# A change to a kernel

A Trainium2 kernel in Tile for eight cores. Each change is traced through the code before it is run; then its result is given, and at the end why.

## The inputs

From the reference program:

~~~python
kernel_name = 'mk_adj_preln_d4_adj_r2_61312c'
~~~

The reference program's inputs, by name, type and shape, before any split over the cores:

~~~text
x: bfloat16 [8, 1024, 256]
adj: bfloat16 [8, 1024, 1024]
nodemask: bfloat16 [8, 1024]
L0_gnn_Wqk: bfloat16 [256, 512]
L0_gnn_Wv: bfloat16 [256, 256]
L1_gnn_Wq: bfloat16 [256, 256]
L1_gnn_bq: bfloat16 [256]
L1_gnn_Wk: bfloat16 [256, 256]
L1_gnn_bk: bfloat16 [256]
L1_gnn_Wv: bfloat16 [256, 256]
L1_gnn_bv: bfloat16 [256]
L1_gnn_Wo: bfloat16 [256, 256]
L1_gnn_bo: bfloat16 [256]
L2_gnn_W1: bfloat16 [512, 256]
L2_gnn_b1: bfloat16 [512]
L2_gnn_gamma: bfloat16 [512]
L2_gnn_beta: bfloat16 [512]
L2_gnn_W2: bfloat16 [256, 512]
L2_gnn_b2: bfloat16 [256]
L3_gnn_Wq_w: bfloat16 [256, 256]
L3_gnn_Wq_b: bfloat16 [256]
L3_gnn_Wk_w: bfloat16 [256, 256]
L3_gnn_Wk_b: bfloat16 [256]
L3_gnn_Wv_w: bfloat16 [256, 256]
L3_gnn_Wv_b: bfloat16 [256]
~~~

## The kernel

This version passes the check below.

~~~python
from concourse import bass, mybir
from concourse.masks import make_identity
from concourse.replica_groups import get_cc_xor_peer_info
BF = mybir.dt.bfloat16
F32 = mybir.dt.float32
ALU = mybir.AluOpType
ACT = mybir.ActivationFunctionType
AX = mybir.AxisListType
ET = mybir.EngineType
N = 1024
D = 256
P = 128
T = N // P
H = 8
HD = D // H
L1_SCALE = 2.0 * HD ** -0.5
NEG = -3.0e38
EPS = 1e-5
LAG = 8
def input_shard_spec():
    b = ("core_a", "core_b", "hbm")
    return {"x": (b, None, None), "adj": (b, None, None), "nodemask": (b, None)}
def kernel(tc, ins, outs):
    nc = tc.nc
    with (
        tc.sbuf_pool(name="const", bufs=1) as cp,
        tc.sbuf_pool(name="work", bufs=3) as wp,
        tc.sbuf_pool(name="att", bufs=4) as ap_,
        tc.psum_pool(name="psS", bufs=2) as psS,
        tc.psum_pool(name="psB", bufs=4) as psB,
        tc.manual_schedule(engines={ET.PE, ET.Activation, ET.DVE, ET.Pool, ET.SP}),
    ):
        build(tc, nc, ins, outs[0], cp, wp, ap_, psS, psB)
def build(tc, nc, ins, out, cp, wp, ap_, psS, psB):
    x_in, adj_in, mask_in = ins["x"], ins["adj"], ins["nodemask"]
    V, S, G_, PE, SP = nc.vector, nc.scalar, nc.gpsimd, nc.tensor, nc.sync
    def ps_small(shape, dtype=F32):
        return psB.tile(shape, dtype, name="b")
    S.preload_act_table_set("natural_log_exp_and_others")
    xb = cp.tile([P, T, D], BF, name="xb", tag="t_xb_qT")
    xpm = cp.tile([P, T, D], BF, name="xpm", tag="t_xpm_h2")
    adjT = cp.tile([P, T, N], BF, name="adjT")
    adj = cp.tile([P, T, N], BF, name="adj", tag="t_adj_ev")
    wqkT = cp.tile([P, 4, D], BF, name="wqkT", tag="t_wqk_W1")
    w0 = cp.tile([P, 2, 2 * D], BF, name="w0", tag="t_w0_W2")
    adj_rows = adj_in[0].rearrange("(p t) k -> t p k", t=T)
    xb_src = x_in[0].rearrange("(t p) d -> p t d", p=P)
    SP.dma_start(out=xb[:, 0:4, :], in_=xb_src[:, 0:4, :])
    S.dma_start(out=xb[:, 4:8, :], in_=xb_src[:, 4:8, :])
    for t in range(T):
        SP.dma_start_transpose(out=adjT[:, :, t * P:(t + 1) * P], in_=adj_rows[t])
        if t == 0:
            SP.dma_start_transpose(out=wqkT[:], in_=ins["L0_gnn_Wqk"][:, :])
    S.dma_start(out=w0[:, :, D:2 * D], in_=ins["L0_gnn_Wv"][:, :].rearrange("(a p) o -> p a o", p=P))
    S.dma_start(out=xpm[:], in_=x_in[0].rearrange("(p t) d -> p t d", t=T))
    def wT(name, rows, cols, tag=None):
        t = cp.tile([P, cols // P, rows], BF, name=name + "T", tag=tag or name + "T")
        SP.dma_start_transpose(out=t[:], in_=ins[name][:, :])
        return t
    WkT = wT("L1_gnn_Wk", D, D)
    WqT = wT("L1_gnn_Wq", D, D)
    adj_pm = adj_in[0].rearrange("(p t) k -> p t k", t=T)
    SP.dma_start(out=adj[:, 0:2, :], in_=adj_pm[:, 0:2, :])
    WvT = wT("L1_gnn_Wv", D, D)
    SP.dma_start(out=adj[:, 2:8, :], in_=adj_pm[:, 2:8, :])
    WoT = wT("L1_gnn_Wo", D, D)
    vec = cp.tile([30, P], BF, name="vec")
    r = 0
    for v, n in [
        (mask_in, 8), (ins["L1_gnn_bq"], 2), (ins["L1_gnn_bk"], 2), (ins["L1_gnn_bv"], 2),
        (ins["L2_gnn_b1"], 4), (ins["L2_gnn_gamma"], 4), (ins["L2_gnn_beta"], 4),
        (ins["L3_gnn_Wq_b"], 2), (ins["L3_gnn_Wk_b"], 2),
    ]:
        src = v[0, :] if len(v.shape) == 2 else v[:]
        G_.dma_start(out=vec[r:r + n, :], in_=src.rearrange("(r p) -> r p", p=P))
        r += n
    mpm = cp.tile([P, T], BF, name="mpm")
    G_.dma_start(out=mpm[:], in_=mask_in[0].rearrange("(p t) -> p t", t=T))
    ident = cp.tile([P, P], BF, name="ident")
    make_identity(nc, ident[:])
    identf = cp.tile([P, P], F32, name="identf")
    make_identity(nc, identf[:])
    ones_row = cp.tile([1, P], F32, name="ones_row")
    G_.memset(ones_row[:], 1.0)
    ones_mat = cp.tile([P, P], F32, name="ones_mat")
    G_.memset(ones_mat[:], 1.0)
    mean_mat = cp.tile([P, P], BF, name="mean_mat")
    G_.memset(mean_mat[:], 1.0 / 512)
    neghalf = cp.tile([P, 1], F32, name="neghalf")
    G_.memset(neghalf[:], -0.5)
    epsc = cp.tile([P, 1], F32, name="epsc")
    G_.memset(epsc[:], EPS)
    hmask = cp.tile([P, 4], F32, name="hmask")
    G_.memset(hmask[:], 0.0)
    for j in range(4):
        G_.memset(hmask[32 * j:32 * j + 32, j:j + 1], 1.0)
    def bc_load(name):
        t = cp.tile([P, D], BF, name=name + "_bc")
        G_.dma_start(out=t[:], in_=ins[name][:].partition_broadcast(P))
        return t
    bo_bc, b2_bc, bv3_bc = bc_load("L1_gnn_bo"), bc_load("L2_gnn_b2"), bc_load("L3_gnn_Wv_b")
    qTz = cp.tile([P, H, N], BF, name="qTz", tag="t_qTz_ev")
    G_.memset(qTz[:, :, 512:1024], 0.0)
    def rstd(dst, var, scale=1.0):
        S.activation(dst, var, ACT.Ln, bias=epsc[:], scale=scale)
        S.activation(dst, dst, ACT.Exp, scale=-0.5)
    def tr_pair(xn, hT, t, slots, eng="s"):
        ps = ps_small([P, 2, 2 * P], BF)
        for k in range(2):
            for a in range(2):
                PE.transpose(ps[:, a, k * P:(k + 1) * P], xn[:, t + k, a * P:(a + 1) * P], ident[:])
        if not slots:
            S.activation(hT[:, :, t * P:(t + 2) * P], ps[:], ACT.Relu)
            return
        for a in range(2):
            o = hT[:, a, :].rearrange("p (q t) -> p t q", t=T)[:, t:t + 2, :]
            i = ps[:, a, :].rearrange("p (t q) -> p t q", t=2)
            if eng == "v":
                V.tensor_copy(o, i)
            else:
                S.copy(o, i)
    def stats_all(ts, src, mv):
        prev = None
        for t in ts:
            st = wp.tile([P, 6], F32, name="bnst")
            V.bn_stats(st[:], src(t))
            if prev is not None:
                V.bn_aggr(mv[:, prev[0], :], prev[1][:])
            prev = (t, st)
        V.bn_aggr(mv[:, prev[0], :], prev[1][:])
    def relu_ln(dst, src, mv, rs, nm, t):
        G_.tensor_scalar(nm[:, t:t + 1], mv[:, t, 0:1], rs[:, t:t + 1], -1.0, ALU.mult, ALU.mult)
        S.activation(dst, src, ACT.Relu, bias=nm[:, t:t + 1], scale=rs[:, t:t + 1])
    mv0 = cp.tile([P, T, 2], F32, name="mv0")
    rs0 = cp.tile([P, T], F32, name="rs0")
    xn0 = cp.tile([P, T, D], BF, name="xn0", tag="t_xn")
    hm = cp.tile([P, T, D], BF, name="hm", tag="t_hm_z2")
    h0T = cp.tile([P, 2, N], BF, name="h0T", tag="t_hT")
    for g in range(2):
        stats_all(range(4 * g, 4 * g + 4), lambda t: xb[:, t, :], mv0)
        rstd(rs0[:, 4 * g:4 * g + 4], mv0[:, 4 * g:4 * g + 4, 1])
    vps = ps_small([P, 30], BF)
    PE.transpose(vps[:], vec[:], ident[0:30, 0:30])
    vT = cp.tile([P, 30], F32, name="vT")
    V.tensor_copy(vT[:], vps[:])
    maskT, bqT, bkT, bvT = vT[:, 0:8], vT[:, 8:10], vT[:, 10:12], vT[:, 12:14]
    b1T, gamT, betT = vT[:, 14:18], vT[:, 18:22], vT[:, 22:26]
    b3qT, b3kT = vT[:, 26:28], vT[:, 28:30]
    for t in range(T + 1):
        if t < T:
            V.tensor_scalar(
                xn0[:, t, :], xb[:, t, :], mv0[:, t, 0:1], rs0[:, t:t + 1], ALU.subtract, ALU.mult
            )
        if t:
            V.tensor_scalar(hm[:, t - 1, :], xn0[:, t - 1, :], 0.0, maskT[:, t - 1:t], ALU.max, ALU.mult)
    for t in (0, 2):
        tr_pair(xn0, h0T, t, False)
    for a in range(2):
        ps = ps_small([P, D])
        for tb in range(2):
            PE.matmul(
                ps[:], wqkT[:, tb, a * P:(a + 1) * P], wqkT[:, 2 + tb, :], start=tb == 0, stop=tb == 1
            )
        S.copy(w0[:, a, 0:D], ps[:])
    for t in (4, 6):
        tr_pair(xn0, h0T, t, False)
    HT = cp.tile([P, T, N], BF, name="HT", tag="t_HT_wt3")
    HB = cp.tile([P, T, N], BF, name="HB", tag="t_HB_rr")
    x = cp.tile([P, T, D], F32, name="x")
    wl = cp.tile([P, T], F32, name="wl")
    be = cp.tile([P, T], F32, name="be")
    h0T_s = h0T[:].rearrange("p a (q t) -> p a t q", t=T)
    qts = {}
    def qv_mm(t):
        ps = ps_small([P, 2 * D])
        for a in range(2):
            PE.matmul(ps[:], h0T_s[:, a, t, :], w0[:, a, :], start=a == 0, stop=a == 1)
        qts[t] = wp.tile([P, D], F32, name="qt", bufs=2)
        S.copy(qts[t][:], ps[:, 0:D])
        S.copy(x[:, t, :], ps[:, D:2 * D])
    qv_mm(0)
    for t in range(T):
        ps = ps_small([P, D])
        for j in range(T):
            PE.matmul(ps[:], adjT[:, j, t * P:(t + 1) * P], hm[:, j, :], start=j == 0, stop=j == T - 1)
        if t + 1 < T:
            qv_mm(t + 1)
        junk = wp.tile([P, D], BF, name="junk", bufs=2)
        V.tensor_tensor_reduce(
            out=junk[:], in0=ps[:], in1=qts[t][:], scale=1.0 / 16, scalar=0.0,
            op0=ALU.mult, op1=ALU.add, accum_out=wl[:, t:t + 1],
        )
        for e in ([2 * t, 2 * t + 1] if t < 4 else []):
            V.tensor_scalar(
                HT[:, e, :], adjT[:, e, :], 0.0, 0.0, ALU.not_equal, ALU.add, accum_out=be[:, e:e + 1]
            )
        if t == 4:
            V.tensor_scalar_max(be[:], be[:], 1.0)
            V.reciprocal(be[:], be[:])
        for e in ([2 * t - 8, 2 * t - 7] if 4 <= t < 7 else []):
            V.tensor_scalar_mul(HB[:, e, :], HT[:, e, :], be[:, e:e + 1])
    V.tensor_mul(wl[:], wl[:], mpm[:])
    wmx = cp.tile([P, 1], F32, name="wmx")
    V.reduce_max(wmx[:], wl[:], axis=AX.X)
    ps = ps_small([1, P])
    PE.transpose(ps[:], wmx[:], identf[:])
    gmx = cp.tile([1, 1], F32, name="gmx")
    V.tensor_reduce(gmx[:], ps[:], axis=AX.X, op=ALU.max, negate=True)
    psm = ps_small([P, 1])
    PE.matmul(psm[:], ones_row[:], gmx[:], start=True, stop=True)
    ngm = cp.tile([P, 1], F32, name="ngm")
    V.tensor_copy(ngm[:], psm[:])
    for e in (6, 7):
        V.tensor_scalar_mul(HB[:, e, :], HT[:, e, :], be[:, e:e + 1])
    we = cp.tile([P, T], F32, name="we")
    wes = cp.tile([P, 1], F32, name="wes")
    S.activation(we[:], wl[:], ACT.Exp, bias=ngm[:], scale=1.0, accum_out=wes[:])
    psz = ps_small([P, 1])
    PE.matmul(psz[:], ones_mat[:], wes[:], start=True, stop=True)
    rz0 = cp.tile([P, 1], F32, name="rz0")
    V.reciprocal(rz0[:], psz[:])
    sm = cp.tile([P, T], F32, name="sm")
    V.tensor_scalar_mul(sm[:], we[:], rz0[:])
    Gm = cp.tile([P, T, N], BF, name="Gm")
    def g_work():
        for m in range(T):
            c0 = m * P
            while c0 < N:
                w = min(512, N - c0)
                ps = ps_small([P, w])
                for e in range(T):
                    PE.matmul(
                        ps[:], HT[:, e, m * P:(m + 1) * P], HB[:, e, c0:c0 + w], start=e == 0, stop=e == T - 1
                    )
                    if e == T - 1:
                        S.copy(Gm[:, m, c0:c0 + w], ps[:])
                        c0 += w
                        if c0 == N and m < T - 1:
                            SP.dma_start_transpose(
                                out=Gm[:, m + 1:T, m * P:(m + 1) * P], in_=Gm[:, m, (m + 1) * P:N]
                            )
                    yield
    gw = g_work()
    hn1 = cp.tile([P, T, D], BF, name="hn1", tag="t_xn")
    h1T = cp.tile([P, 2, N], BF, name="h1T", tag="t_hT")
    mv1 = cp.tile([P, T, 2], F32, name="mv1")
    rs1 = cp.tile([P, T], F32, name="rs1")
    nm1 = cp.tile([P, T], F32, name="nm1")
    for t in range(0, T, 2):
        sts = []
        for k in (t, t + 1):
            V.scalar_tensor_tensor(x[:, k, :], x[:, k, :], sm[:, k:k + 1], xpm[:, k, :], ALU.mult, ALU.add)
        for k in (t, t + 1):
            sts.append(wp.tile([P, 6], F32, name="bnst"))
            V.bn_stats(sts[-1][:], x[:, k, :])
        for k in (t, t + 1):
            V.bn_aggr(mv1[:, k, :], sts[k - t][:])
        rstd(rs1[:, t:t + 2], mv1[:, t:t + 2, 1])
        for k in (t, t + 1):
            relu_ln(hn1[:, k, :], x[:, k, :], mv1, rs1, nm1, k)
        for _ in range(4):
            next(gw)
        tr_pair(hn1, h1T, t, True, "v" if t == 6 else "s")
    kT = cp.tile([P, 2, N], BF, name="kT", tag="t_kT")
    qT = cp.tile([P, 2, N], BF, name="qT", tag="t_xb_qT")
    def nat(dst, m, half):
        return dst[:, m, :].rearrange("p (q t) -> p t q", t=T)[:, 4 * half:4 * half + 4, :]
    def proj(W, hT, m, half):
        ps = ps_small([P, 512])
        for a in range(2):
            PE.matmul(
                ps[:].rearrange("p (t q) -> p t q", t=4), W[:, a, m * P:(m + 1) * P], nat(hT, a, half),
                start=a == 0, stop=a == 1,
            )
        return ps
    def k_proj(W, bias, dst, hT, m, half, eng):
        ps = proj(W, hT, m, half)[:].rearrange("p (t q) -> p t q", t=4)
        if eng == "v":
            V.tensor_scalar_add(nat(dst, m, half), ps, bias[:, m:m + 1])
        else:
            S.activation(nat(dst, m, half), ps, ACT.Identity, bias=bias[:, m:m + 1])
    def q_proj(W, bias, dst, hT, m, half, eng):
        ps = proj(W, hT, m, half)
        o = dst[:, m, half * 512:(half + 1) * 512]
        if eng == "v":
            V.tensor_scalar_add(o, ps[:], bias[:, m:m + 1])
        else:
            S.activation(o, ps[:], ACT.Identity, bias=bias[:, m:m + 1])
    def q_mask(h):
        V.tensor_scalar_mul(qTz[:, h, 0:512], qT[:, h // 4, 0:512], hmask[:, h % 4:h % 4 + 1])
    def q_strip(h):
        j = 32 * (h % 4)
        SP.dma_start(out=qTz[j:j + 32, h, 512:1024], in_=qT[j:j + 32, h // 4, 512:1024])
    k_proj(WkT, bkT, kT, h1T, 0, 0, "s")
    q_proj(WqT, bqT, qT, h1T, 0, 0, "v")
    k_proj(WkT, bkT, kT, h1T, 0, 1, "s")
    for h in range(4):
        q_mask(h)
    v1 = cp.tile([P, T, H, HD + 1], BF, name="v1", tag="t_v")
    G_.memset(v1[:, :, :, HD:HD + 1], 1.0)
    def v_proj(kt2):
        ps = ps_small([P, 2, D])
        for k in range(2):
            for a in range(2):
                PE.matmul(
                    ps[:, k, :], h1T[:, a, (2 * kt2 + k) * P:(2 * kt2 + k + 1) * P], WvT[:, a, :], start=a == 0, stop=a == 1
                )
        S.copy(
            v1[:, 2 * kt2:2 * kt2 + 2, :, 0:HD], ps[:].rearrange("p k (h d) -> p k h d", h=H)
        )
    c1 = cp.tile([P, D], F32, name="c1")
    def make_c1():
        bvb = cp.tile([P, 2, P], BF, name="bvb")
        G_.tensor_copy(bvb[:], bvT.unsqueeze(2).to_broadcast([P, 2, P]))
        ps = ps_small([P, D])
        for a in range(2):
            PE.matmul(ps[:], bvb[:, a, :], WoT[:, a, :], start=a == 0, stop=a == 1)
        S.copy(c1[:], ps[:])
        G_.tensor_add(c1[:], c1[:], bo_bc[:])
        for t in range(T):
            G_.tensor_add(x[:, t, :], x[:, t, :], c1[:])
    dnc = cp.tile([P, T], F32, name="dnc")
    dnr = cp.tile([P, N], F32, name="dnr")
    def dn_col():
        ps = ps_small([P, T])
        for t in range(T):
            for e in range(T):
                PE.matmul(
                    ps[:, t:t + 1], HT[:, e, t * P:(t + 1) * P], adjT[:, e, 0:1], start=e == 0, stop=e == T - 1
                )
        dmk = wp.tile([P, T], F32, name="dmk")
        V.tensor_single_scalar(dmk[:], ps[:], 0.0, ALU.is_gt)
        V.tensor_scalar_max(dnc[:], ps[:], 1e-37)
        V.reciprocal(dnc[:], dnc[:])
        G_.tensor_mul(dnc[:], dnc[:], dmk[:])
    def dn_row(half):
        ps = ps_small([P, 512])
        for k in range(4):
            t = half * 4 + k
            dg = wp.tile([P, P], F32, name="dg")
            G_.tensor_scalar_mul(dg[:], identf[:], dnc[:, t:t + 1])
            PE.matmul(ps[:, k * P:(k + 1) * P], ones_mat[:], dg[:], start=True, stop=True)
        S.copy(dnr[:, half * 512:(half + 1) * 512], ps[:])
    W1T = W2T = V3T = Wq3 = Wk3 = None
    W2c = cp.tile([P, 4, D + 1], BF, name="W2c")
    t2 = cp.tile([P, D], F32, name="t2")
    def w2_fold():
        W2g = cp.tile([P, 4, D], F32, name="W2g", tag="t_xb_qT")
        W2gb = cp.tile([P, 4, D], BF, name="W2gb", tag="t_hm_z2")
        for hb_ in range(4):
            G_.tensor_scalar_mul(W2g[:, hb_, :], W2T[:, hb_, :], gamT[:, hb_:hb_ + 1])
            G_.tensor_copy(W2gb[:, hb_, :], W2g[:, hb_, :])
            yield
        betb = cp.tile([P, 4, P], BF, name="betb")
        G_.tensor_copy(betb[:], betT.unsqueeze(2).to_broadcast([P, 4, P]))
        G_.memset(W2c[:, :, D:D + 1], 1.0 / 512)
        yield
        ps = ps_small([P, 2, D])
        for hb_ in range(4):
            PE.matmul(ps[:, 0, :], mean_mat[:], W2gb[:, hb_, :], start=hb_ == 0, stop=hb_ == 3)
        for hb_ in range(4):
            PE.matmul(ps[:, 1, :], betb[:, hb_, :], W2T[:, hb_, :], start=hb_ == 0, stop=hb_ == 3)
        w2m = cp.tile([P, D], F32, name="w2m")
        S.copy(w2m[:], ps[:, 0, :])
        S.copy(t2[:], ps[:, 1, :])
        yield
        for hb_ in range(4):
            G_.tensor_sub(W2c[:, hb_, 0:D], W2g[:, hb_, :], w2m[:])
            yield
    M3 = cp.tile([P, 2, D], BF, name="M3")
    b3T = cp.tile([P, 2], F32, name="b3T")
    def l3_fold():
        b3b = cp.tile([P, 2], BF, name="b3b")
        G_.tensor_copy(b3b[:], b3qT)
        yield
        ps = ps_small([P, 2, D])
        for m in range(2):
            for o in range(2):
                PE.matmul(ps[:, m, :], Wq3[:, o, m * P:(m + 1) * P], Wk3[:, o, :], start=o == 0, stop=o == 1)
        S.copy(M3[:], ps[:])
        yield
        ps = ps_small([P, 2])
        for m in range(2):
            for o in range(2):
                PE.matmul(
                    ps[:, m:m + 1], Wk3[:, o, m * P:(m + 1) * P], b3b[:, o:o + 1], start=o == 0, stop=o == 1
                )
        S.copy(b3T[:], ps[:])
        yield
    h2 = cp.tile([P, T, D], BF, name="h2", tag="t_xpm_h2")
    mv2 = cp.tile([P, T, 2], F32, name="mv2")
    rs2 = cp.tile([P, T, 2], F32, name="rs2")
    pts, ptTs, pvs, tmp = {}, {}, {}, {}
    sts = {}
    def s_mm(u):
        t, h = u // H, u % H
        sts[u] = psS.tile([P, N], F32, name="s")
        for half in range(2):
            hs = slice(half * 512, (half + 1) * 512)
            PE.matmul(sts[u][:, hs], qTz[:, h, t * P:(t + 1) * P], kT[:, h // 4, hs], start=True, stop=True)
    def unit(u):
        t = u // H
        prod = ap_.tile([P, N], F32, name="prod")
        mx = wp.tile([P, 2], F32, name="mx", bufs=6)
        V.tensor_tensor_reduce(
            out=prod[:], in0=sts[u][:], in1=adj[:, t, :], scale=L1_SCALE, scalar=NEG,
            op0=ALU.mult, op1=ALU.max, accum_out=mx[:, 0:1],
        )
        G_.tensor_scalar_mul(mx[:, 1:2], mx[:, 0:1], -1.0)
        if u % 2 == 0:
            pts[u // 2] = ap_.tile([P, 2, N], BF, name="pt", bufs=2)
        pt = pts[u // 2]
        S.activation(pt[:, u % 2, :], prod[:], ACT.Exp, bias=mx[:, 1:2], scale=1.0)
        if u % 2:
            ptT = ap_.tile([P, 16, P], BF, name="ptT", bufs=3)
            ptTs[u // 2] = ptT
            SP.dma_start_transpose(out=ptT[:], in_=pt[:].rearrange("p a k -> p (a k)"))
    def pv_unit(u):
        t, h = u // H, u % H
        if h == 0:
            pvs[t] = ps_small([P, H, HD + 1])
        ptT = ptTs[u // 2]
        for kb in range(T):
            PE.matmul(
                pvs[t][:, h, :], ptT[:, (u % 2) * T + kb, :], v1[:, kb, h, :], start=kb == 0, stop=kb == T - 1
            )
    def late(t):
        return t >= T - 2
    def fin_a(t):
        rz = wp.tile([P, H], F32, name="rz")
        V.reciprocal(rz[:], pvs[t][:, :, HD])
        ctx = wp.tile([P, D], BF, name="ctx")
        V.tensor_tensor(
            ctx[:].rearrange("p (h d) -> p h d", h=H), pvs[t][:, :, 0:HD],
            rz[:].unsqueeze(2).to_broadcast([P, H, HD]), op=ALU.mult,
        )
        tmp[t] = ctx
    def fin_b(t):
        ctx = tmp[t]
        cps = ps_small([P, 2, P], BF)
        for a in range(2):
            PE.transpose(cps[:, a, :], ctx[:, a * P:(a + 1) * P], ident[:])
        ctxT = wp.tile([P, 2, P], BF, name="ctxT")
        S.copy(ctxT[:], cps[:])
        tmp[t] = ctxT
    def fin_c(t):
        ctxT = tmp[t]
        ops = ps_small([P, D])
        for a in range(2):
            PE.matmul(ops[:], ctxT[:, a, :], WoT[:, a, :], start=a == 0, stop=a == 1)
        V.tensor_tensor(x[:, t, :], ops[:], x[:, t, :], op=ALU.add)
    def fin_d(t):
        st = wp.tile([P, 6], F32, name="bnst")
        V.bn_stats(st[:], x[:, t, :])
        tmp[t] = st
    def fin_e(t):
        V.bn_aggr(mv2[:, t, :], tmp[t][:])
        r0 = rs2[:, t, 0:1]
        if late(t):
            rstd(r0, mv2[:, t, 1:2])
        else:
            G_.tensor_scalar_add(r0, mv2[:, t, 1:2], EPS)
            G_.tensor_tensor(r0, r0, neghalf[:], op=ALU.pow)
    def fin_f(t):
        r0 = rs2[:, t, 0:1]
        if late(t):
            xn = wp.tile([P, D], BF, name="xn2")
            V.tensor_scalar(xn[:], x[:, t, :], mv2[:, t, 0:1], r0, ALU.subtract, ALU.mult)
            V.tensor_scalar_max(h2[:, t, :], xn[:], 0.0)
        else:
            xn = wp.tile([P, D], BF, name="xn2")
            G_.tensor_scalar(xn[:], x[:, t, :], mv2[:, t, 0:1], r0, ALU.subtract, ALU.mult)
            G_.tensor_scalar_max(h2[:, t, :], xn[:], 0.0)
    def fin_g(t):
        G_.tensor_add(x[:, t, :], x[:, t, :], h2[:, t, :])
        G_.tensor_add(x[:, t, :], x[:, t, :], b2_bc[:])
    NU = T * H
    jobs = {}
    def at(u, fn, *args):
        jobs.setdefault(u, []).append((fn, args))
    def chain(u, gen, step):
        def run():
            if next(gen, "done") != "done":
                at(now[0] + step, run)
        at(u, run)
    now = [0]
    def load_w12():
        nonlocal W1T, W2T
        W1T = wT("L2_gnn_W1", 2 * D, D, "t_wqk_W1")
        W2T = wT("L2_gnn_W2", D, 2 * D, "t_w0_W2")
    def load_w3():
        nonlocal V3T, Wq3, Wk3
        Wq3 = cp.tile([P, 2, D], BF, name="Wq3", tag="L1_gnn_WqT")
        Wk3 = cp.tile([P, 2, D], BF, name="Wk3", tag="L1_gnn_WkT")
        V3T = wT("L3_gnn_Wv_w", D, D, "L1_gnn_WvT")
        for w, n in ((Wq3, "L3_gnn_Wq_w"), (Wk3, "L3_gnn_Wk_w")):
            SP.dma_start(out=w[:], in_=ins[n][:, :].rearrange("(a p) d -> p a d", p=P))
    for u in range(4):
        at(u, v_proj, u)
    for h in range(4, 8):
        at(1, q_mask, h)
        at(2 * h - 2, q_strip, h - 4)
        at(2 * h + 6, q_strip, h)
    at(4, make_c1)
    at(9, dn_col)
    at(13, dn_row, 0)
    at(16, dn_row, 1)
    at(10, load_w12)
    at(12, load_w3)
    at(26, lambda: chain(26, w2_fold(), 2))
    at(17, lambda: chain(17, l3_fold(), 3))
    for u in range(NU):
        for _ in range(2 if u % 2 else 1):
            at(u, lambda: next(gw, None))
    for t in range(T - 1):
        last = t * H + 7 + LAG
        for fn, d in (
            (fin_a, 1), (fin_b, 4), (fin_c, 7), (fin_d, 9), (fin_e, 10), (fin_f, 12), (fin_g, 13)
        ):
            at(last + (d if t < T - 2 else 1 + d // 4), fn, t)
    s_mm(0)
    s_mm(1)
    k_proj(WkT, bkT, kT, h1T, 1, 0, "s")
    q_proj(WqT, bqT, qT, h1T, 1, 0, "s")
    k_proj(WkT, bkT, kT, h1T, 1, 1, "s")
    at(4, q_proj, WqT, bqT, qT, h1T, 0, 1, "s")
    at(5, q_proj, WqT, bqT, qT, h1T, 1, 1, "s")
    oP = []
    def conv1(j):
        if not oP:
            oP.extend(psS.tile([P, N], F32, name="s") for _ in range(2))
        for dd in range(2):
            for half in range(2):
                hs = slice(half * 512, (half + 1) * 512)
                PE.matmul(
                    oP[dd][:, hs], h2[:, j, dd * P:(dd + 1) * P], Gm[:, j, hs], start=j == 0, stop=j == T - 1
                )
    for u in range(NU + LAG):
        now[0] = u
        if u < NU:
            unit(u)
            if 1 <= u < NU - 1:
                s_mm(u + 1)
        if u == NU:
            for _ in gw:
                pass
        if u >= LAG:
            pv_unit(u - LAG)
        if u > NU and u % 2:
            conv1((u - NU) // 2)
        done = 0
        while done < len(jobs.get(u, [])):
            fn, args = jobs[u][done]
            fn(*args)
            done += 1
    fin_a(T - 1)
    conv1(4)
    fin_b(T - 1)
    conv1(5)
    fin_c(T - 1)
    fin_d(T - 1)
    fin_e(T - 1)
    conv1(6)
    fin_f(T - 1)
    conv1(7)
    fin_g(T - 1)
    oT = cp.tile([P, 2, N], BF, name="oT", tag="t_xb_qT")
    rr = cp.tile([P, 8, N], BF, name="rr", tag="t_HB_rr")
    z2 = cp.tile([P, T, D], BF, name="z2", tag="t_hm_z2")
    sv = cp.tile([P, T, 2], F32, name="sv")
    sr = cp.tile([P, T], F32, name="sr")
    for half in range(2):
        hs = slice(half * 512, (half + 1) * 512)
        for dd in range(2):
            V.tensor_mul(oT[:, dd, hs], oP[dd][:, hs], dnr[:, hs])
    for half in range(2):
        hs = slice(half * 512, (half + 1) * 512)
        for m in range(4):
            ps = ps_small([P, 512])
            for a in range(2):
                PE.matmul(ps[:], W1T[:, a, m * P:(m + 1) * P], oT[:, a, hs], start=a == 0, stop=a == 1)
            S.activation(rr[:, m, hs], ps[:], ACT.Relu, bias=b1T[:, m:m + 1])
            V.tensor_mul(rr[:, 4 + m, hs], rr[:, m, hs], rr[:, m, hs])
    def z_mm(t, ps):
        ts_ = slice(t * P, (t + 1) * P)
        for hb_ in range(4):
            PE.matmul(ps[:, 0:D + 1], rr[:, hb_, ts_], W2c[:, hb_, :], start=hb_ == 0, stop=hb_ == 3)
        for hb_ in range(4):
            PE.matmul(
                ps[:, D + 1:D + 2], rr[:, 4 + hb_, ts_], mean_mat[:, 0:1], start=hb_ == 0, stop=hb_ == 3
            )
        V.tensor_copy(sv[:, t, :], ps[:, D:D + 2])
    for g in range(2):
        gs = slice(4 * g, 4 * g + 4)
        if g == 0:
            s_tiles = [psS.tile([P, N], F32, name="s") for _ in range(2)]
            zps = [s_tiles[k // 2][:, (k % 2) * 512:(k % 2) * 512 + D + 2] for k in range(4)]
        else:
            zps = [ps_small([P, D + 2])[:] for _ in range(4)]
        for k in range(4):
            z_mm(4 * g + k, zps[k])
        nv = wp.tile([P, 4], F32, name="nv")
        V.tensor_mul(nv[:], sv[:, gs, 0], sv[:, gs, 0])
        V.tensor_sub(nv[:], sv[:, gs, 1], nv[:])
        V.tensor_scalar_max(nv[:], nv[:], 0.0)
        rstd(sr[:, gs], nv[:])
        for k in range(4):
            t = 4 * g + k
            V.scalar_tensor_tensor(z2[:, t, :], zps[k][:, 0:D], sr[:, t:t + 1], t2[:], ALU.mult, ALU.add)
    hn3 = cp.tile([P, T, D], BF, name="hn3", tag="t_xn")
    h3T = cp.tile([P, 2, N], BF, name="h3T", tag="t_hT")
    mv3 = cp.tile([P, T, 2], F32, name="mv3")
    rs3 = cp.tile([P, T], F32, name="rs3")
    nm3 = cp.tile([P, T], F32, name="nm3")
    st3 = {}
    def conv2(t):
        ps = ps_small([P, D])
        for j in range(T):
            PE.matmul(ps[:], Gm[:, j, t * P:(t + 1) * P], z2[:, j, :], start=j == 0, stop=j == T - 1)
        V.scalar_tensor_tensor(x[:, t, :], ps[:], dnc[:, t:t + 1], x[:, t, :], ALU.mult, ALU.add)
        st3[t] = wp.tile([P, 6], F32, name="bnst")
        V.bn_stats(st3[t][:], x[:, t, :])
    def ln3_pair(t):
        for k in (t, t + 1):
            V.bn_aggr(mv3[:, k, :], st3[k][:])
        rstd(rs3[:, t:t + 2], mv3[:, t:t + 2, 1])
        for k in (t, t + 1):
            relu_ln(hn3[:, k, :], x[:, k, :], mv3, rs3, nm3, k)
    q3 = cp.tile([P, 2, N], BF, name="q3", tag="t_xb_qT")
    v3 = cp.tile([P, T, D + 1], BF, name="v3", tag="t_v")
    G_.memset(v3[:, :, D:D + 1], 1.0)
    for t in range(T):
        conv2(t)
        if t % 2:
            ln3_pair(t - 1)
        if t in (4, 6):
            tr_pair(hn3, h3T, t - 4, True, "v" if t == 6 else "s")
    tr_pair(hn3, h3T, 4, True, "v")
    for m in range(2):
        q_proj(M3, b3T, q3, h3T, m, 0, "v")
    tr_pair(hn3, h3T, 6, True, "v")
    for t in range(T):
        G_.tensor_add(x[:, t, :], x[:, t, :], bv3_bc[:])
    wt3 = cp.tile([P, T, N], BF, name="wt3", tag="t_HT_wt3")
    def scores3(half, kp):
        hs = slice(half * 512, (half + 1) * 512)
        st = psS.tile([P, 2, 512], F32, name="s")
        for kk in range(2):
            kt = kp * 2 + kk
            for a in range(2):
                PE.matmul(st[:, kk, :], h3T[:, a, kt * P:(kt + 1) * P], q3[:, a, hs], start=a == 0, stop=a == 1)
        ex = wp.tile([P, 2, 512], BF, name="ex", tag="ex", bufs=2)
        S.activation(ex[:], st[:], ACT.Exp)
        V.tensor_mul(wt3[:, kp * 2:kp * 2 + 2, hs], ex[:], adjT[:, kp * 2:kp * 2 + 2, hs])
    def v3_proj(kt):
        ps = ps_small([P, D])
        for a in range(2):
            PE.matmul(ps[:], h3T[:, a, kt * P:(kt + 1) * P], V3T[:, a, :], start=a == 0, stop=a == 1)
        V.tensor_copy(v3[:, kt, 0:D], ps[:])
    evA = cp.tile([P, 2, 8, 512], BF, name="evA", tag="t_qTz_ev")
    evB = cp.tile([P, 2, 8, 512], BF, name="evB", tag="t_adj_ev")
    ev = [evA[:, 0], evA[:, 1], evB[:, 0], evB[:, 1]]
    oq = cp.tile([P, 4, 2 * D], BF, name="oq", tag="t_xpm_h2")
    out_v = out[:, :, :].rearrange("b (p t) d -> p b t d", t=T)
    with tc.collective(replica_groups=[list(range(8))], shared_outs=[evA[:], evB[:]], sems=4) as cc:
        def pv3(t):
            ps = ps_small([P, D + 1])
            for kt in range(T):
                PE.matmul(ps[:], wt3[:, kt, t * P:(t + 1) * P], v3[:, kt, :], start=kt == 0, stop=kt == T - 1)
            rz = wp.tile([P, 1], F32, name="rz3")
            V.reciprocal(rz[:], ps[:, D:D + 1])
            q = t // 2
            V.scalar_tensor_tensor(
                oq[:, q, (t % 2) * D:(t % 2) * D + D], ps[:, 0:D], rz[:], x[:, t, :], ALU.mult, ALU.add
            )
            if t % 2:
                send(q)
        def send(q):
            for arm in tc.SwitchCoreId([ET.Pool, ET.SP], n=128):
                r = arm.logical % 8
                if r == 0:
                    if q == 0:
                        cc.wait_entry_barrier(synchronizes=[ev[q]])
                    SP.dma_start(
                        out=out_v[:, 0, 2 * q:2 * q + 2, :], in_=oq[:, q, :].rearrange("p (t d) -> p t d", t=2)
                    )
                else:
                    to = get_cc_xor_peer_info(arm.logical, r)
                    cc.remote_dma(
                        ev[q][:, r, :], oq[:, q, :], remote_sem=cc.sems[q], pid=to.peer_pid,
                        routing_id=to.peer_routing_id, dma_engine_mask=to.peer_dma_mask,
                    )
        def store(q):
            for arm in tc.SwitchCoreId([ET.Pool, ET.SP], n=128):
                if arm.logical % 8 == 0:
                    n = sum(
                        bin(get_cc_xor_peer_info(arm.logical + r, r).peer_dma_mask).count("1") for r in range(1, 8)
                    )
                    cc.wait_inc(cc.sems[q], n, acquire=[ev[q]])
                    for bs in (slice(1, 4), slice(4, 8)):
                        SP.dma_start(
                            out=out_v[:, bs, 2 * q:2 * q + 2, :],
                            in_=ev[q][:, bs, :].rearrange("p b (t d) -> p b t d", t=2),
                        )
        scores3(0, 0)
        for m in range(2):
            q_proj(M3, b3T, q3, h3T, m, 1, "v")
        scores3(0, 1)
        v3_proj(0)
        v3_proj(1)
        scores3(0, 2)
        v3_proj(2)
        v3_proj(3)
        scores3(0, 3)
        v3_proj(4)
        v3_proj(5)
        scores3(1, 0)
        v3_proj(6)
        v3_proj(7)
        pv3(0)
        scores3(1, 1)
        pv3(1)
        scores3(1, 2)
        scores3(1, 3)
        pv3(2)
        pv3(3)
        store(0)
        pv3(4)
        pv3(5)
        store(1)
        pv3(6)
        pv3(7)
        store(2)
        store(3)
~~~

## The check

Each version is built for the chip and then run in the instruction-level simulator with its race detector on. The run must end, and the outputs must be finite and agree with the reference within bounds. A version can fail by a data race, a semaphore race, a deadlock, NaN or inf, wrong values, a read of memory that it has not written, or a refusal by the build. The simulator fills memory that was never written with NaN and refuses most reads of bytes that still belong to an earlier tile. Tile gives a tile its slot at its first write; tiles of one tag take their slots in the order in which the code first writes them, while other ready work may be reordered; a deadlock over slots is found when the kernel is built.

## Change 1, to the kernel above

~~~diff
--- before.py
+++ after.py
@@ -47,6 +47,8 @@
     xb_src = x_in[0].rearrange("(t p) d -> p t d", p=P)
     SP.dma_start(out=xb[:, 0:4, :], in_=xb_src[:, 0:4, :])
     S.dma_start(out=xb[:, 4:8, :], in_=xb_src[:, 4:8, :])
+    mrow = cp.tile([T, P], BF, name="mrow")
+    S.dma_start(out=mrow[:], in_=mask_in[0].rearrange("(r p) -> r p", p=P))
     for t in range(T):
         SP.dma_start_transpose(out=adjT[:, :, t * P:(t + 1) * P], in_=adj_rows[t])
         if t == 0:
@@ -64,10 +66,16 @@
     WvT = wT("L1_gnn_Wv", D, D)
     SP.dma_start(out=adj[:, 2:8, :], in_=adj_pm[:, 2:8, :])
     WoT = wT("L1_gnn_Wo", D, D)
-    vec = cp.tile([30, P], BF, name="vec")
+    epsc = cp.tile([P, 1], F32, name="epsc")
+    G_.memset(epsc[:], EPS)
+    neghalf = cp.tile([P, 1], F32, name="neghalf")
+    G_.memset(neghalf[:], -0.5)
+    ident = cp.tile([P, P], BF, name="ident")
+    make_identity(nc, ident[:])
+    vec = cp.tile([22, P], BF, name="vec")
     r = 0
     for v, n in [
-        (mask_in, 8), (ins["L1_gnn_bq"], 2), (ins["L1_gnn_bk"], 2), (ins["L1_gnn_bv"], 2),
+        (ins["L1_gnn_bq"], 2), (ins["L1_gnn_bk"], 2), (ins["L1_gnn_bv"], 2),
         (ins["L2_gnn_b1"], 4), (ins["L2_gnn_gamma"], 4), (ins["L2_gnn_beta"], 4),
         (ins["L3_gnn_Wq_b"], 2), (ins["L3_gnn_Wk_b"], 2),
     ]:
@@ -76,8 +84,6 @@
         r += n
     mpm = cp.tile([P, T], BF, name="mpm")
     G_.dma_start(out=mpm[:], in_=mask_in[0].rearrange("(p t) -> p t", t=T))
-    ident = cp.tile([P, P], BF, name="ident")
-    make_identity(nc, ident[:])
     identf = cp.tile([P, P], F32, name="identf")
     make_identity(nc, identf[:])
     ones_row = cp.tile([1, P], F32, name="ones_row")
@@ -86,10 +92,6 @@
     G_.memset(ones_mat[:], 1.0)
     mean_mat = cp.tile([P, P], BF, name="mean_mat")
     G_.memset(mean_mat[:], 1.0 / 512)
-    neghalf = cp.tile([P, 1], F32, name="neghalf")
-    G_.memset(neghalf[:], -0.5)
-    epsc = cp.tile([P, 1], F32, name="epsc")
-    G_.memset(epsc[:], EPS)
     hmask = cp.tile([P, 4], F32, name="hmask")
     G_.memset(hmask[:], 0.0)
     for j in range(4):
@@ -99,8 +101,9 @@
         G_.dma_start(out=t[:], in_=ins[name][:].partition_broadcast(P))
         return t
     bo_bc, b2_bc, bv3_bc = bc_load("L1_gnn_bo"), bc_load("L2_gnn_b2"), bc_load("L3_gnn_Wv_b")
-    qTz = cp.tile([P, H, N], BF, name="qTz", tag="t_qTz_ev")
-    G_.memset(qTz[:, :, 512:1024], 0.0)
+    NQ = 4
+    qTz = cp.tile([P, NQ, H, P], BF, name="qTz")
+    G_.memset(qTz[:], 0.0)
     def rstd(dst, var, scale=1.0):
         S.activation(dst, var, ACT.Ln, bias=epsc[:], scale=scale)
         S.activation(dst, dst, ACT.Exp, scale=-0.5)
@@ -139,13 +142,10 @@
     for g in range(2):
         stats_all(range(4 * g, 4 * g + 4), lambda t: xb[:, t, :], mv0)
         rstd(rs0[:, 4 * g:4 * g + 4], mv0[:, 4 * g:4 * g + 4, 1])
-    vps = ps_small([P, 30], BF)
-    PE.transpose(vps[:], vec[:], ident[0:30, 0:30])
-    vT = cp.tile([P, 30], F32, name="vT")
-    V.tensor_copy(vT[:], vps[:])
-    maskT, bqT, bkT, bvT = vT[:, 0:8], vT[:, 8:10], vT[:, 10:12], vT[:, 12:14]
-    b1T, gamT, betT = vT[:, 14:18], vT[:, 18:22], vT[:, 22:26]
-    b3qT, b3kT = vT[:, 26:28], vT[:, 28:30]
+    mps = ps_small([P, T], BF)
+    PE.transpose(mps[:], mrow[:], ident[0:T, 0:T])
+    maskT = cp.tile([P, T], F32, name="maskT")
+    V.tensor_copy(maskT[:], mps[:])
     for t in range(T + 1):
         if t < T:
             V.tensor_scalar(
@@ -179,6 +179,13 @@
         S.copy(qts[t][:], ps[:, 0:D])
         S.copy(x[:, t, :], ps[:, D:2 * D])
     qv_mm(0)
+    vps = ps_small([P, 22], BF)
+    PE.transpose(vps[:], vec[:], ident[0:22, 0:22])
+    vT = cp.tile([P, 22], F32, name="vT")
+    S.copy(vT[:], vps[:])
+    bqT, bkT, bvT = vT[:, 0:2], vT[:, 2:4], vT[:, 4:6]
+    b1T, gamT, betT = vT[:, 6:10], vT[:, 10:14], vT[:, 14:18]
+    b3qT = vT[:, 18:20]
     for t in range(T):
         ps = ps_small([P, D])
         for j in range(T):
@@ -246,21 +253,6 @@
     mv1 = cp.tile([P, T, 2], F32, name="mv1")
     rs1 = cp.tile([P, T], F32, name="rs1")
     nm1 = cp.tile([P, T], F32, name="nm1")
-    for t in range(0, T, 2):
-        sts = []
-        for k in (t, t + 1):
-            V.scalar_tensor_tensor(x[:, k, :], x[:, k, :], sm[:, k:k + 1], xpm[:, k, :], ALU.mult, ALU.add)
-        for k in (t, t + 1):
-            sts.append(wp.tile([P, 6], F32, name="bnst"))
-            V.bn_stats(sts[-1][:], x[:, k, :])
-        for k in (t, t + 1):
-            V.bn_aggr(mv1[:, k, :], sts[k - t][:])
-        rstd(rs1[:, t:t + 2], mv1[:, t:t + 2, 1])
-        for k in (t, t + 1):
-            relu_ln(hn1[:, k, :], x[:, k, :], mv1, rs1, nm1, k)
-        for _ in range(4):
-            next(gw)
-        tr_pair(hn1, h1T, t, True, "v" if t == 6 else "s")
     kT = cp.tile([P, 2, N], BF, name="kT", tag="t_kT")
     qT = cp.tile([P, 2, N], BF, name="qT", tag="t_xb_qT")
     def nat(dst, m, half):
@@ -286,16 +278,54 @@
             V.tensor_scalar_add(o, ps[:], bias[:, m:m + 1])
         else:
             S.activation(o, ps[:], ACT.Identity, bias=bias[:, m:m + 1])
+    def q_strips(t):
+        ts_ = slice(t * P, (t + 1) * P)
+        for j in range(4):
+            js = slice(32 * j, 32 * j + 32)
+            SP.dma_start(out=qTz[js, t % NQ, j::4, :], in_=qT[js, :, ts_])
     def q_mask(h):
-        V.tensor_scalar_mul(qTz[:, h, 0:512], qT[:, h // 4, 0:512], hmask[:, h % 4:h % 4 + 1])
-    def q_strip(h):
-        j = 32 * (h % 4)
-        SP.dma_start(out=qTz[j:j + 32, h, 512:1024], in_=qT[j:j + 32, h // 4, 512:1024])
+        V.tensor_scalar_mul(qTz[:, 0, h, :], qT[:, h // 4, 0:P], hmask[:, h % 4:h % 4 + 1])
+    def ln1_x(t):
+        sts = []
+        for k in (t, t + 1):
+            V.scalar_tensor_tensor(x[:, k, :], x[:, k, :], sm[:, k:k + 1], xpm[:, k, :], ALU.mult, ALU.add)
+        for k in (t, t + 1):
+            sts.append(wp.tile([P, 6], F32, name="bnst"))
+            V.bn_stats(sts[-1][:], x[:, k, :])
+        for k in (t, t + 1):
+            V.bn_aggr(mv1[:, k, :], sts[k - t][:])
+        rstd(rs1[:, t:t + 2], mv1[:, t:t + 2, 1])
+    def ln1_h(t):
+        for k in (t, t + 1):
+            relu_ln(hn1[:, k, :], x[:, k, :], mv1, rs1, nm1, k)
+    def g_fill(n):
+        for _ in range(n):
+            next(gw)
+    g_fill(2)
+    ln1_x(0)
+    ln1_x(2)
+    ln1_h(0)
+    g_fill(4)
+    ln1_x(4)
+    ln1_h(2)
+    tr_pair(hn1, h1T, 0, True)
+    ln1_x(6)
+    ln1_h(4)
+    tr_pair(hn1, h1T, 2, True)
+    for k in (6, 7):
+        V.tensor_scalar(hn1[:, k, :], x[:, k, :], mv1[:, k, 0:1], rs1[:, k:k + 1], ALU.subtract, ALU.mult)
+    for k in (6, 7):
+        V.tensor_scalar_max(hn1[:, k, :], hn1[:, k, :], 0.0)
     k_proj(WkT, bkT, kT, h1T, 0, 0, "s")
     q_proj(WqT, bqT, qT, h1T, 0, 0, "v")
+    tr_pair(hn1, h1T, 4, True)
+    tr_pair(hn1, h1T, 6, True, "v")
     k_proj(WkT, bkT, kT, h1T, 0, 1, "s")
     for h in range(4):
         q_mask(h)
+    q_proj(WqT, bqT, qT, h1T, 1, 0, "v")
+    k_proj(WkT, bkT, kT, h1T, 1, 0, "s")
+    k_proj(WkT, bkT, kT, h1T, 1, 1, "s")
     v1 = cp.tile([P, T, H, HD + 1], BF, name="v1", tag="t_v")
     G_.memset(v1[:, :, :, HD:HD + 1], 1.0)
     def v_proj(kt2):
@@ -317,17 +347,18 @@
             PE.matmul(ps[:], bvb[:, a, :], WoT[:, a, :], start=a == 0, stop=a == 1)
         S.copy(c1[:], ps[:])
         G_.tensor_add(c1[:], c1[:], bo_bc[:])
-        for t in range(T):
-            G_.tensor_add(x[:, t, :], x[:, t, :], c1[:])
     dnc = cp.tile([P, T], F32, name="dnc")
     dnr = cp.tile([P, N], F32, name="dnr")
+    dn_ps = []
+    def dn_part(t):
+        if t == 0:
+            dn_ps.append(ps_small([P, T]))
+        for e in range(T):
+            PE.matmul(
+                dn_ps[0][:, t:t + 1], HT[:, e, t * P:(t + 1) * P], adjT[:, e, 0:1], start=e == 0, stop=e == T - 1
+            )
     def dn_col():
-        ps = ps_small([P, T])
-        for t in range(T):
-            for e in range(T):
-                PE.matmul(
-                    ps[:, t:t + 1], HT[:, e, t * P:(t + 1) * P], adjT[:, e, 0:1], start=e == 0, stop=e == T - 1
-                )
+        ps = dn_ps[0]
         dmk = wp.tile([P, T], F32, name="dmk")
         V.tensor_single_scalar(dmk[:], ps[:], 0.0, ALU.is_gt)
         V.tensor_scalar_max(dnc[:], ps[:], 1e-37)
@@ -397,7 +428,7 @@
         sts[u] = psS.tile([P, N], F32, name="s")
         for half in range(2):
             hs = slice(half * 512, (half + 1) * 512)
-            PE.matmul(sts[u][:, hs], qTz[:, h, t * P:(t + 1) * P], kT[:, h // 4, hs], start=True, stop=True)
+            PE.matmul(sts[u][:, hs], qTz[:, t % NQ, h, :], kT[:, h // 4, hs], start=True, stop=True)
     def unit(u):
         t = u // H
         prod = ap_.tile([P, N], F32, name="prod")
@@ -408,11 +439,11 @@
         )
         G_.tensor_scalar_mul(mx[:, 1:2], mx[:, 0:1], -1.0)
         if u % 2 == 0:
-            pts[u // 2] = ap_.tile([P, 2, N], BF, name="pt", bufs=2)
+            pts[u // 2] = ap_.tile([P, 2, N], BF, name="pt", bufs=3)
         pt = pts[u // 2]
         S.activation(pt[:, u % 2, :], prod[:], ACT.Exp, bias=mx[:, 1:2], scale=1.0)
         if u % 2:
-            ptT = ap_.tile([P, 16, P], BF, name="ptT", bufs=3)
+            ptT = ap_.tile([P, 16, P], BF, name="ptT", bufs=4)
             ptTs[u // 2] = ptT
             SP.dma_start_transpose(out=ptT[:], in_=pt[:].rearrange("p a k -> p (a k)"))
     def pv_unit(u):
@@ -462,17 +493,21 @@
             G_.tensor_scalar_add(r0, mv2[:, t, 1:2], EPS)
             G_.tensor_tensor(r0, r0, neghalf[:], op=ALU.pow)
     def fin_f(t):
+        def half(k):
+            c = slice(k * P, (k + 1) * P)
+            G_.tensor_scalar(h2[:, t, c], x[:, t, c], mv2[:, t, 0:1], r0, ALU.subtract, ALU.mult)
+            G_.tensor_scalar_max(h2[:, t, c], h2[:, t, c], 0.0)
         r0 = rs2[:, t, 0:1]
         if late(t):
             xn = wp.tile([P, D], BF, name="xn2")
             V.tensor_scalar(xn[:], x[:, t, :], mv2[:, t, 0:1], r0, ALU.subtract, ALU.mult)
             V.tensor_scalar_max(h2[:, t, :], xn[:], 0.0)
         else:
-            xn = wp.tile([P, D], BF, name="xn2")
-            G_.tensor_scalar(xn[:], x[:, t, :], mv2[:, t, 0:1], r0, ALU.subtract, ALU.mult)
-            G_.tensor_scalar_max(h2[:, t, :], xn[:], 0.0)
+            half(0)
+            at(now[0] + 1, half, 1)
     def fin_g(t):
         G_.tensor_add(x[:, t, :], x[:, t, :], h2[:, t, :])
+    def fin_h(t):
         G_.tensor_add(x[:, t, :], x[:, t, :], b2_bc[:])
     NU = T * H
     jobs = {}
@@ -499,15 +534,20 @@
         at(u, v_proj, u)
     for h in range(4, 8):
         at(1, q_mask, h)
-        at(2 * h - 2, q_strip, h - 4)
-        at(2 * h + 6, q_strip, h)
+    at(0, q_strips, 1)
+    for t in range(2, T):
+        at(8 * t - 13 if t < NQ else 8 * (t - NQ) + 10, q_strips, t)
+    for t in range(T):
+        at(7 + t, lambda t=t: G_.tensor_add(x[:, t, :], x[:, t, :], c1[:]))
     at(4, make_c1)
-    at(9, dn_col)
-    at(13, dn_row, 0)
-    at(16, dn_row, 1)
+    for t in range(T):
+        at(8 + t, dn_part, t)
+    at(16, dn_col)
+    at(18, dn_row, 0)
+    at(20, dn_row, 1)
     at(10, load_w12)
     at(12, load_w3)
-    at(26, lambda: chain(26, w2_fold(), 2))
+    at(40, lambda: chain(40, w2_fold(), 2))
     at(17, lambda: chain(17, l3_fold(), 3))
     for u in range(NU):
         for _ in range(2 if u % 2 else 1):
@@ -515,16 +555,13 @@
     for t in range(T - 1):
         last = t * H + 7 + LAG
         for fn, d in (
-            (fin_a, 1), (fin_b, 4), (fin_c, 7), (fin_d, 9), (fin_e, 10), (fin_f, 12), (fin_g, 13)
+            (fin_a, 1), (fin_b, 4), (fin_c, 7), (fin_d, 9), (fin_e, 10), (fin_f, 12), (fin_g, 14), (fin_h, 15)
         ):
             at(last + (d if t < T - 2 else 1 + d // 4), fn, t)
     s_mm(0)
     s_mm(1)
-    k_proj(WkT, bkT, kT, h1T, 1, 0, "s")
-    q_proj(WqT, bqT, qT, h1T, 1, 0, "s")
-    k_proj(WkT, bkT, kT, h1T, 1, 1, "s")
     at(4, q_proj, WqT, bqT, qT, h1T, 0, 1, "s")
-    at(5, q_proj, WqT, bqT, qT, h1T, 1, 1, "s")
+    at(6, q_proj, WqT, bqT, qT, h1T, 1, 1, "s")
     oP = []
     def conv1(j):
         if not oP:
@@ -564,6 +601,7 @@
     fin_f(T - 1)
     conv1(7)
     fin_g(T - 1)
+    fin_h(T - 1)
     oT = cp.tile([P, 2, N], BF, name="oT", tag="t_xb_qT")
     rr = cp.tile([P, 8, N], BF, name="rr", tag="t_HB_rr")
     z2 = cp.tile([P, T, D], BF, name="z2", tag="t_hm_z2")
@@ -657,7 +695,7 @@
         for a in range(2):
             PE.matmul(ps[:], h3T[:, a, kt * P:(kt + 1) * P], V3T[:, a, :], start=a == 0, stop=a == 1)
         V.tensor_copy(v3[:, kt, 0:D], ps[:])
-    evA = cp.tile([P, 2, 8, 512], BF, name="evA", tag="t_qTz_ev")
+    evA = cp.tile([P, 2, 8, 512], BF, name="evA", tag="t_HB_rr")
     evB = cp.tile([P, 2, 8, 512], BF, name="evB", tag="t_adj_ev")
     ev = [evA[:, 0], evA[:, 1], evB[:, 0], evB[:, 1]]
     oq = cp.tile([P, 4, 2 * D], BF, name="oq", tag="t_xpm_h2")
~~~

### Trace

1. Hunks in order.
- `mrow` [8,128] bf16 is loaded on the Activation queue.
- `epsc`, `neghalf` and `ident` move ahead of `vec`, which shrinks to 22 rows.
- `qTz` becomes [P,4,8,128] under its own tag, zeroed whole.
- The mask gets its own transpose into `maskT`; the `vec` transpose moves after `qv_mm(0)`, evacuated by ACT.
- The LN1 loop is split into `ln1_x`, `ln1_h` and `g_fill`; tiles 6 and 7 normalise on DVE.
- The `c1` adds are spread over units 7 to 14; `dn_col` is split into `dn_part`, with one PSUM tile kept over units.
- `pt` goes to 3 buffers, `ptT` to 4. `fin_f` is halved, `fin_h` is added, `w2_fold` moves to 40.
- `evA` moves to tag `t_HB_rr`.

2. Do the vector indices match? Rows: bq 0:2, bk 2:4, bv 4:6, b1 6:10, gamma 10:14, beta 14:18, Wq_b 18:20, Wk_b 20:22. The new slices `bqT, bkT, bvT = vT[:, 0:2], vT[:, 2:4], vT[:, 4:6]`, `b1T` 6:10, `gamT` 10:14, `betT` 14:18 and `b3qT` 18:20 agree. `b3kT` had no reader. The first use of `vT` is `k_proj(... bkT ...)`, after `S.copy(vT[:], vps[:])`.

3. Mask: `PE.transpose(mps[:], mrow[:], ident[0:T, 0:T])` gives [128,8] bf16. The Trainium skill's PSUM page says a 2-byte transpose writes pairs as 4-byte words, so an odd count or misaligned run would spoil neighbours; 8 and 22 are even with unit step, so both land right. `maskT` is F32, a legal [P,1] scalar in `maskT[:, t - 1:t]`, written before the `hm` loop.

4. Is `epsc` still written before `rstd`? Its memset is now earlier, and Tile orders the Pool write before the ACT read.

5. `qTz` contents. `q_mask(h)` fills slot 0, head h, from qT columns 0:128 times `hmask`. `q_strips(t)` writes `qTz[js, t % NQ, j::4, :]`: j=0 takes heads 0 and 4, j=3 takes heads 3 and 7, shape [32,2,128]; the source `qT[js, :, ts_]` is [32,2,128]. Head j+4a is group a, partitions 32j to 32j+31, matching `qT[:, h // 4]`. Rows outside the strip stay zero from `G_.memset(qTz[:], 0.0)`, and every reuse of a slot writes the same strips, so no stale rows survive.

6. Timing of the strips. t=1 at unit 0, t=2 at 8*2-13=3, t=3 at 11, t=4 at 10, t=5 at 18, t=6 at 26, t=7 at 34. Reads: `s_mm(8t)` is issued at unit 8t-1, so 7, 15, 23, 31, 39, 47, 55; every write precedes it. Overwrites: slot 0 is last read by `s_mm(7)` at unit 6, before 10; slot 1 by `s_mm(15)` at 14, before 18; slot 3 by `s_mm(31)` at 30, before 34. Semaphores for these come from Tile in code order. Columns 128:512 need half 0 of both m, done before the unit loop; columns 512 and up need `q_proj(...0,1)` at 4 and `q_proj(...1,1)` at 6, before 10. Heads 4 to 7 of t=0 are masked at unit 1, and `s_mm(4)` comes at unit 3.

7. LN1 order. `tr_pair(...0...)` follows `ln1_h(0)`, `tr_pair(...2...)` follows `ln1_h(2)`. `k_proj(...0,0)` reads `nat(hT,a,0)`, the t=0..3 positions only, which those two pairs wrote. Half 1 comes after pairs 4 and 6. Tiles 6 and 7 have mean and `rs1` from `ln1_x(6)`; subtract, multiply, then max in bf16 equals ReLU of the norm. `bnst` holds two live tiles of three.

8. `g_work` steps: group counts 2,2,2,2,1,1,1,1 make 12, times 8 is 96. Units supply 96, plus `g_fill` 6, and a drain at NU. `HB` and `Gm` are complete.

9. Does `dn_ps` starve the four psB slots? It lives from unit 8 to `dn_col` at 16. Live then: `pvs[0]` (unit 8 on), `dn_ps`, the open `gw` tile. At unit 16 `pv_unit(8)` allocates `pvs[1]` before the jobs: four in all, exactly fitting. The `gw` count is 6+24=30 after unit 15, so step 31 at unit 16 continues the open group (24 to 32) and allocates nothing. `dn_col` and `fin_a(0)` then free two. Step 33, in unit 17, allocates after them. Units 9 to 15 hold no more than three plus a replacement `gw` tile. `dn_row` runs at 18 and 20, the `l3_fold` tiles at 20 and 23. No cycle is found.

10. Interleaving in that bank: `dn_part` closes each column's group before the next starts. The PSUM page says `first_mm` clears bits, not data, so finished columns stay. No other tile is in that bank, and DVE reads only at unit 16.

11. `c1` adds: `make_c1` at 4, adds at 7..14, `fin_c(0)` at 22. Ordered.

12. `fin_f`: for t=0, half 0 at 27, half 1 at 28, `fin_g` 29, `fin_h` 30. For t=5, 67, 68, 69, 70, within 71. For t=6 the late branch puts `fin_f`, `fin_g`, `fin_h` all at 67 in list order. `conv1(0..3)` runs at 65..71 on finished `h2`; `conv1(5)` follows the loop. `r0` is set before `half(0)` is called. t=7 gets its explicit `fin_h`.

13. Slot reuse: `W2g` takes `t_xb_qT` at 40; the last reader of `qT` is `q_strips(7)` at 34. The fold ends by 60, before `oT`. `Wq3` and `Wk3` load at 12, after the last projections at 6.

14. `evA` in `t_HB_rr`: 2*8*512*2 = 16 KiB, as `HB` and `rr`. The last read of `rr` is `z_mm(7)`, ahead of conv2 and of `tc.collective`. Could a peer write early? `shared_outs=[evA[:], evB[:]]` guards it; the release needs only earlier work.

15. Space in bytes: the old version sums to roughly 160,352 const, 13,984 work, 36,864 att, or 211,200. The change: -8192 (`qTz`), +4096 (`pt`), +4096 (`ptT`), +256 (`mrow`), +32 (`maskT`), -32 (`vT`). That gives about 211,456 against the Trainium skill's about 208 KiB on the SBUF page. It fits, by about 1.3 KiB.

16. Legality: Pool's new operands, among them `x`, `h2` and `c1`, are all SBUF. DMAs touch no PSUM. `j::4` steps along the free dimension, and dim 0 steps single partitions.

17. Nothing found leads to a failure. The riskiest new accesses are the rotating `qTz` slots, closed by `8 * (t - NQ) + 10` landing after `s_mm(8(t-4)+7)`, and the four-deep psB peak at unit 16, closed by the open `gw` group. The residual doubt is the thin SBUF margin. The forecast is a pass.

Verdict before the run: it passes the check (chance of passing: 85 in 100).

### Result

The version passed the check.

## Why change 1 passed

A near version deadlocked:

~~~text
concourse.bass_interp.DeadlockException: Deadlock detected!
Tile W2g_1280 (needed by I-1282, InstTensorScalarPtr from kernel.py::382) is waiting for a slot of tag 't_xb_qT' of pool 'const' (bufs=1); all of that tag's slots are held by qT_463.
If the tiles on a line above must be live at the same time, raise bufs= for their tag or give some of them another tag.
Core 0, ins I-1283, InstTensorCopy from kernel.py::383 deadlocked waiting for instruction I-1282, InstTensorScalarPtr from kernel.py::382 to complete in instruction I-1283
[cut]
~~~

From that version to this one:

~~~diff
--- before.py
+++ after.py
@@ -548,5 +548,5 @@
     at(10, load_w12)
     at(12, load_w3)
-    at(26, lambda: chain(26, w2_fold(), 2))
+    at(40, lambda: chain(40, w2_fold(), 2))
     at(17, lambda: chain(17, l3_fold(), 3))
     for u in range(NU):
~~~

The tightest place is tag `t_xb_qT`, with one slot in pool `const`. `W2g` takes it after `qT`, so `qT` must have no reader left when `w2_fold` first writes `W2g`. The change turns the strip copies into `q_strips(t)`, each reading `qT[js, :, ts_]`; by `8 * (t - NQ) + 10` the last three fall at units 18, 26 and 34.

The near version differs only in `at(26, lambda: chain(26, w2_fold(), 2))`. There `W2g`'s first write is coded at unit 26, ahead of `q_strips(7)` at 34. The message says so: `W2g_1280` waits for the slot, held by `qT_463`, and I-1283 waits on I-1282. The circle likely closes through Pool: its later `mx[:, 1:2]` negations queue behind that write, the exps from unit 27 on need them, and on the SP queue `q_strips(7)` is coded behind the `pt` transposes that wait for those exps.

With `chain(40, ...)` the write follows every read, 34 before 40. In the earlier passing kernel the last `q_strip` ran at 2*7+6 = 20, so 26 was late enough.

The deciding rule, from the message and the check's statement, is that a tile gets its slot at its first write and a tag with `bufs=1` holds one live tile.

The trace in hindsight. The forecast was right. Step 13 decided it: `W2g` at 40 against `q_strips(7)` at 34, the pair that the near version reverses. Recounted and agreeing: the strip units and score reads of step 6; 12 groups and 96 steps in step 8; four psB tiles at unit 16 in step 9; the `fin_f` to `fin_h` units in step 12; 211,456 bytes against about 208 KiB in step 15. Step 17 ranked the `qTz` slots and the psB peak as riskiest, although the `qT` slot is the one the near run shows breaking. The pass settles the doubt about the SBUF margin and the psB peak for this build; it settles nothing about a chip.

To carry over. When a change moves reads of a tile to later units, list every tile that shares its single-slot tag and check that the next one's first write is coded after the last moved read.
